# Splitting the embedding dot products into high and low float32r parts, with smaller one-hot groups and shared SBUF buffers

A Trainium2 kernel in raw Bass, reviewed for correctness before it was run.

## The reference

~~~python
import numpy as np
import jax
import jax.numpy as jnp
def _softmax(x, axis=-1):
    return jax.nn.softmax(x, axis=axis)
def _gelu(x):
    return jax.nn.gelu(x, approximate=True)
def _silu(x):
    return jax.nn.silu(x)
def _sigmoid(x):
    return jax.nn.sigmoid(x)
def _layernorm(x, axis=-1, eps=1e-05):
    m = jnp.mean(x, axis=axis, keepdims=True)
    v = jnp.var(x, axis=axis, keepdims=True)
    return (x - m) / jnp.sqrt(v + eps)
def _scatter_add(tgt, idx, src, axis=0):
    return tgt.at[idx].add(src)
def _segment_sum(src, seg, n):
    return jax.ops.segment_sum(src, seg, n)
kernel_name = 'mk_dlrm_tower_d1_rec_r8_786a94'
def setup_inputs(seed: int=0):
    np.random.seed(seed)
    _w = jnp.asarray
    def _rec_inputs():
        import jax
        import jax.numpy as jnp
        _tk = jax.random.key(seed)
        dense_ctx = jax.random.normal(jax.random.fold_in(_tk, 190), (2048, 16), jnp.float32)
        ids = jnp.stack([jax.random.randint(jax.random.fold_in(_tk, 200 + f), (2048,), 0, v, jnp.int32) for f, v in enumerate([12500, 12500, 125000, 12500, 1000, 1250, 1250, 12500, 1250, 12500, 1250, 1250, 12500, 1000, 1250, 12500, 1250, 12500, 1000, 1000, 1250, 1000, 1000, 1000, 1250, 1250, 1250])], axis=1)
        tbl_0 = 0.05 * jax.random.normal(jax.random.fold_in(_tk, 500 + 0), (12500, 128), jnp.float32)
        tbl_1 = 0.05 * jax.random.normal(jax.random.fold_in(_tk, 500 + 1), (12500, 128), jnp.float32)
        tbl_2 = 0.05 * jax.random.normal(jax.random.fold_in(_tk, 500 + 2), (125000, 128), jnp.float32)
        tbl_3 = 0.05 * jax.random.normal(jax.random.fold_in(_tk, 500 + 3), (12500, 128), jnp.float32)
        tbl_4 = 0.05 * jax.random.normal(jax.random.fold_in(_tk, 500 + 4), (1000, 128), jnp.float32)
        tbl_5 = 0.05 * jax.random.normal(jax.random.fold_in(_tk, 500 + 5), (1250, 128), jnp.float32)
        tbl_6 = 0.05 * jax.random.normal(jax.random.fold_in(_tk, 500 + 6), (1250, 128), jnp.float32)
        tbl_7 = 0.05 * jax.random.normal(jax.random.fold_in(_tk, 500 + 7), (12500, 128), jnp.float32)
        tbl_8 = 0.05 * jax.random.normal(jax.random.fold_in(_tk, 500 + 8), (1250, 128), jnp.float32)
        tbl_9 = 0.05 * jax.random.normal(jax.random.fold_in(_tk, 500 + 9), (12500, 128), jnp.float32)
        tbl_10 = 0.05 * jax.random.normal(jax.random.fold_in(_tk, 500 + 10), (1250, 128), jnp.float32)
        tbl_11 = 0.05 * jax.random.normal(jax.random.fold_in(_tk, 500 + 11), (1250, 128), jnp.float32)
        tbl_12 = 0.05 * jax.random.normal(jax.random.fold_in(_tk, 500 + 12), (12500, 128), jnp.float32)
        tbl_13 = 0.05 * jax.random.normal(jax.random.fold_in(_tk, 500 + 13), (1000, 128), jnp.float32)
        tbl_14 = 0.05 * jax.random.normal(jax.random.fold_in(_tk, 500 + 14), (1250, 128), jnp.float32)
        tbl_15 = 0.05 * jax.random.normal(jax.random.fold_in(_tk, 500 + 15), (12500, 128), jnp.float32)
        tbl_16 = 0.05 * jax.random.normal(jax.random.fold_in(_tk, 500 + 16), (1250, 128), jnp.float32)
        tbl_17 = 0.05 * jax.random.normal(jax.random.fold_in(_tk, 500 + 17), (12500, 128), jnp.float32)
        tbl_18 = 0.05 * jax.random.normal(jax.random.fold_in(_tk, 500 + 18), (1000, 128), jnp.float32)
        tbl_19 = 0.05 * jax.random.normal(jax.random.fold_in(_tk, 500 + 19), (1000, 128), jnp.float32)
        tbl_20 = 0.05 * jax.random.normal(jax.random.fold_in(_tk, 500 + 20), (1250, 128), jnp.float32)
        tbl_21 = 0.05 * jax.random.normal(jax.random.fold_in(_tk, 500 + 21), (1000, 128), jnp.float32)
        tbl_22 = 0.05 * jax.random.normal(jax.random.fold_in(_tk, 500 + 22), (1000, 128), jnp.float32)
        tbl_23 = 0.05 * jax.random.normal(jax.random.fold_in(_tk, 500 + 23), (1000, 128), jnp.float32)
        tbl_24 = 0.05 * jax.random.normal(jax.random.fold_in(_tk, 500 + 24), (1250, 128), jnp.float32)
        tbl_25 = 0.05 * jax.random.normal(jax.random.fold_in(_tk, 500 + 25), (1250, 128), jnp.float32)
        tbl_26 = 0.05 * jax.random.normal(jax.random.fold_in(_tk, 500 + 26), (1250, 128), jnp.float32)
        _rk = jax.random.fold_in(_tk, 7)
        W_top1 = 0.0521996 * jax.random.normal(jax.random.fold_in(_tk, 801), (367, 512), jnp.float32)
        W_top2 = 0.0441942 * jax.random.normal(jax.random.fold_in(_tk, 802), (512, 256), jnp.float32)
        W_top3 = 0.0625 * jax.random.normal(jax.random.fold_in(_tk, 803), (256, 1), jnp.float32)
        b_top1 = jnp.zeros((512,), jnp.float32)
        b_top2 = jnp.zeros((256,), jnp.float32)
        return (dense_ctx, ids, tbl_0, tbl_1, tbl_2, tbl_3, tbl_4, tbl_5, tbl_6, tbl_7, tbl_8, tbl_9, tbl_10, tbl_11, tbl_12, tbl_13, tbl_14, tbl_15, tbl_16, tbl_17, tbl_18, tbl_19, tbl_20, tbl_21, tbl_22, tbl_23, tbl_24, tbl_25, tbl_26, W_top1, b_top1, W_top2, b_top2, W_top3)
    dense_ctx, ids, tbl_0, tbl_1, tbl_2, tbl_3, tbl_4, tbl_5, tbl_6, tbl_7, tbl_8, tbl_9, tbl_10, tbl_11, tbl_12, tbl_13, tbl_14, tbl_15, tbl_16, tbl_17, tbl_18, tbl_19, tbl_20, tbl_21, tbl_22, tbl_23, tbl_24, tbl_25, tbl_26, W_top1, b_top1, W_top2, b_top2, W_top3 = _rec_inputs()
    def _L0_rec_setup():
        import jax, jax.numpy as jnp
        import numpy as np
        def _tri_indices(num_feas):
            return np.array([i * num_feas + j for j in range(1, num_feas) for i in range(j)], dtype=np.int32)
        key = jax.random.key(seed)
        batch, num_feas, embed_dim = (2048, 27, 128)
        inputs = jax.random.normal(key, (batch, num_feas, embed_dim), dtype=jnp.float32)
        return {'inputs': inputs, 'num_feas': num_feas}
    _L0_rec_all = _L0_rec_setup()
    _L0_rec_in = {k: v for k, v in _L0_rec_all.items() if k in ()}
    del _L0_rec_all
    return {'dense_ctx': dense_ctx, 'ids': ids, 'tbl_0': tbl_0, 'tbl_1': tbl_1, 'tbl_2': tbl_2, 'tbl_3': tbl_3, 'tbl_4': tbl_4, 'tbl_5': tbl_5, 'tbl_6': tbl_6, 'tbl_7': tbl_7, 'tbl_8': tbl_8, 'tbl_9': tbl_9, 'tbl_10': tbl_10, 'tbl_11': tbl_11, 'tbl_12': tbl_12, 'tbl_13': tbl_13, 'tbl_14': tbl_14, 'tbl_15': tbl_15, 'tbl_16': tbl_16, 'tbl_17': tbl_17, 'tbl_18': tbl_18, 'tbl_19': tbl_19, 'tbl_20': tbl_20, 'tbl_21': tbl_21, 'tbl_22': tbl_22, 'tbl_23': tbl_23, 'tbl_24': tbl_24, 'tbl_25': tbl_25, 'tbl_26': tbl_26, 'W_top1': W_top1, 'b_top1': b_top1, 'W_top2': W_top2, 'b_top2': b_top2, 'W_top3': W_top3}
def reference(dense_ctx, ids, tbl_0, tbl_1, tbl_2, tbl_3, tbl_4, tbl_5, tbl_6, tbl_7, tbl_8, tbl_9, tbl_10, tbl_11, tbl_12, tbl_13, tbl_14, tbl_15, tbl_16, tbl_17, tbl_18, tbl_19, tbl_20, tbl_21, tbl_22, tbl_23, tbl_24, tbl_25, tbl_26, W_top1, b_top1, W_top2, b_top2, W_top3):
    import jax
    import jax.numpy as jnp
    def _L0_rec_ref(inputs, num_feas):
        import jax, jax.numpy as jnp
        import numpy as np
        def _tri_indices(num_feas):
            return np.array([i * num_feas + j for j in range(1, num_feas) for i in range(j)], dtype=np.int32)
        dot = jnp.einsum('bnd,bmd->bnm', inputs, inputs)
        idx = jnp.asarray(_tri_indices(num_feas))
        flat = dot.reshape(inputs.shape[0], num_feas * num_feas)
        return flat[:, idx]
    e = jnp.stack([tbl_0[ids[:, 0]], tbl_1[ids[:, 1]], tbl_2[ids[:, 2]], tbl_3[ids[:, 3]], tbl_4[ids[:, 4]], tbl_5[ids[:, 5]], tbl_6[ids[:, 6]], tbl_7[ids[:, 7]], tbl_8[ids[:, 8]], tbl_9[ids[:, 9]], tbl_10[ids[:, 10]], tbl_11[ids[:, 11]], tbl_12[ids[:, 12]], tbl_13[ids[:, 13]], tbl_14[ids[:, 14]], tbl_15[ids[:, 15]], tbl_16[ids[:, 16]], tbl_17[ids[:, 17]], tbl_18[ids[:, 18]], tbl_19[ids[:, 19]], tbl_20[ids[:, 20]], tbl_21[ids[:, 21]], tbl_22[ids[:, 22]], tbl_23[ids[:, 23]], tbl_24[ids[:, 24]], tbl_25[ids[:, 25]], tbl_26[ids[:, 26]]], axis=1)
    z = _L0_rec_ref(e, 27)
    z = z.reshape(z.shape[0], -1)
    h = jnp.concatenate([z, dense_ctx], axis=1)
    h = jnp.maximum(h @ W_top1 + b_top1, 0.0)
    h = jnp.maximum(h @ W_top2 + b_top2, 0.0)
    y = h @ W_top3
    return y
_drawn_inputs = setup_inputs
def setup_inputs(seed=0):
    import zlib
    import numpy as np
    out = dict(_drawn_inputs(seed))
    spreads = {'b_top1': (0.0, 0.1), 'b_top2': (0.0, 0.1)}
    factors = {}
    for name, (base, spread) in spreads.items():
        noise = np.random.default_rng([zlib.crc32(name.encode()), seed]).standard_normal(out[name].shape)
        drawn = base * np.exp(spread * noise) if base else spread * noise
        out[name] = jnp.asarray(drawn.astype(out[name].dtype))
    for name, factor in factors.items():
        out[name] = (out[name] * factor).astype(out[name].dtype)
    return out
~~~

## The kernel before

This version passed the check below.

~~~python
from contextlib import ExitStack
import concourse.bass as bass
from concourse import mybir
P = 128
F32 = mybir.dt.float32
F32R = mybir.dt.float32r
I32 = mybir.dt.int32
ONE_HOT = (4, 13, 18, 19, 20, 21, 22, 23, 24)
ROWS_PER_CHUNK = 125
ALU = mybir.AluOpType
ACT = mybir.ActivationFunctionType
def dlrm_tower(nc, dense, ids, idsT, tables, w1, b1, w2, b2, w3, y):
    B, FEATS = ids.shape
    D = tables[0].shape[1]
    DENSE = dense.shape[1]
    H1, H2 = w2.shape
    FLAT = w1.shape[0]
    PAIRS = FEATS * (FEATS - 1) // 2
    assert D == P and FLAT == PAIRS + DENSE
    TILE = P
    TT = 4
    BLOCK = TILE * TT
    BLOCKS = B // BLOCK
    ROWS = 32
    J = P // ROWS
    G = BLOCK // J
    GT = TILE // J
    N = FEATS - 1
    PER_BANK = 4
    GATHERED = [f for f in range(FEATS) if f not in ONE_HOT]
    GF = len(GATHERED)
    QUADS = -(-GF // PER_BANK)
    HALF = BLOCK // 2
    HT = HALF // TILE
    O = len(ONE_HOT)
    R = ROWS_PER_CHUNK
    CHUNKS = [tables[f].shape[0] // R for f in ONE_HOT]
    MAXC = max(CHUNKS)
    GROUP = MAXC // 2
    SLOTS = 4
    GH = 2 * O
    O_FIRST = (O + 1) // 2
    STEPS = O + HT * QUADS
    STAGES = 4
    assert all(tables[f].shape[0] == R * c and c % 2 == 0 for f, c in zip(ONE_HOT, CHUNKS))
    assert 2 * GH % SLOTS == 0 and 2 * STEPS % 2 == 0
    UNIT = 2 * PER_BANK
    UNITS = GT // UNIT
    ZB = -(-N // PER_BANK)
    KC = -(-FLAT // P)
    C1 = H1 // P
    C2 = H2 // P
    def quad(q):
        return GATHERED[q * PER_BANK:(q + 1) * PER_BANK]
    assert all(quad(q)[-1] - quad(q)[0] == len(quad(q)) - 1 for q in range(QUADS))
    def group_chunks(o, i):
        return range(i * CHUNKS[o] // 2, (i + 1) * CHUNKS[o] // 2)
    def one_hot_step(o):
        return o if o < O_FIRST else o + QUADS
    def quad_step(t, q):
        return O_FIRST + q if t == 0 else O + QUADS + q
    ctx = ExitStack()
    with ctx:
        def sb(name, shape, dt=F32):
            return ctx.enter_context(nc.sbuf_tensor(name, shape, dt))
        def ps(name, shape):
            return ctx.enter_context(nc.psum_tensor(name, shape, F32))
        def sem(name):
            return ctx.enter_context(nc.semaphore(name))
        idx = sb("idx", [P, TT, FEATS], I32)
        emb = sb("emb", [P, 2, GF, D])
        tbl_parts = sb("tbl_parts", [R, 2, sum(CHUNKS), D], F32R)
        ids_rows = sb("ids_rows", [R, O, HALF], I32)
        one_hot = sb("one_hot", [R, SLOTS, GROUP, HALF], F32R)
        row_i = sb("row_i", [R, MAXC], I32)
        row_of = sb("row_of", [R, MAXC])
        embT = sb("embT", [P, 2, TILE, ROWS])
        gram = sb("gram", [P, N, G])
        flat = sb("flat", [P, J, FLAT])
        flatT = sb("flatT", [P, KC, BLOCK])
        h1T = sb("h1T", [P, C1, BLOCK])
        h2T = sb("h2T", [P, C2, BLOCK])
        y_sb = sb("y_sb", [1, BLOCK])
        w1_sb = sb("w1_sb", [P, KC, H1])
        w2_sb = sb("w2_sb", [P, C1, H2])
        w3_sb = sb("w3_sb", [P, C2])
        b1_sb = sb("b1_sb", [P, C1])
        b2_sb = sb("b2_sb", [P, C2])
        ident = sb("ident", [P, P])
        gram_flat = gram[0:R, :, :].rearrange("p n g -> p (n g)")
        stage = [gram_flat[:, 0:MAXC * D], gram_flat[:, MAXC * D:2 * MAXC * D],
                 h1T[0:R, :, :].rearrange("p c n -> p (c n)")[:, 0:MAXC * D],
                 flatT[0:R, :, :].rearrange("p c n -> p (c n)")[:, 0:MAXC * D]]
        part_at = [sum(CHUNKS[:o]) for o in range(O)]
        embT_ps = [ps(f"embT_ps{i}", [P, 512]) for i in range(2)]
        gram_ps = [ps(f"gram_ps{i}", [P, 2, 512]) for i in range(2)]
        late_ps = [ps(f"late_ps{i}", [P, 512]) for i in range(2)]
        ident_zeroed = sem("ident_zeroed")
        ident_ready = sem("ident_ready")
        pad_zeroed = sem("pad_zeroed")
        weights_loaded = sem("weights_loaded")
        idx_loaded = [sem(f"idx_loaded{t}") for t in range(TT)]
        gathered = [[sem(f"gathered{b}_{q}") for q in range(QUADS)] for b in range(2)]
        gather_allowed = sem("gather_allowed")
        turned = sem("turned")
        rows_numbered = sem("rows_numbered")
        row_of_ready = sem("row_of_ready")
        staged = [sem(f"staged{i}") for i in range(STAGES)]
        high_ready = sem("high_ready")
        low_ready = sem("low_ready")
        ids_loaded = [sem(f"ids_loaded{o}") for o in range(O)]
        one_hot_built = sem("one_hot_built")
        one_hot_used = sem("one_hot_used")
        embT_ready = sem("embT_ready")
        dotted = sem("dotted")
        gram_ready = sem("gram_ready")
        z_turned = sem("z_turned")
        flat_ready = sem("flat_ready")
        dense_loaded = sem("dense_loaded")
        flat_turned = sem("flat_turned")
        flatT_ready = sem("flatT_ready")
        h1_summed = sem("h1_summed")
        h1_ready = sem("h1_ready")
        h2_summed = sem("h2_summed")
        h2_ready = sem("h2_ready")
        y_summed = sem("y_summed")
        y_ready = sem("y_ready")
        y_stored = sem("y_stored")
        block = ctx.enter_context(nc.Block())
        def each_block(eng, body):
            body(0)
            with eng.Fori(1, BLOCKS) as s:
                body(s)
        def first(s):
            return isinstance(s, int) and s == 0
        @block.sync
        def _(sp):
            def load_idx(s, t):
                if not first(s):
                    sp.wait_ge(turned, QUADS * (TT * (s - 1) + t + 1))
                sp.dma_start(idx[:, t, :], ids[bass.ds(s * BLOCK + t * TILE, TILE), :]).then_inc(idx_loaded[t], 16)
            def load_ids(s, half):
                for o, f in enumerate(ONE_HOT):
                    if not (first(s) and half == 0):
                        sp.wait_ge(one_hot_built, GH * (2 * s + half - 1) + 2 * (o + 1))
                    src = idsT[f:f + 1, bass.ds(s * BLOCK + half * HALF, HALF)].to_broadcast([R, HALF])
                    sp.dma_start(ids_rows[:, o, :], src).then_inc(ids_loaded[o], 16)
            def load_dense(s):
                if not first(s):
                    sp.wait_ge(flat_turned, KC * s)
                src = dense[bass.ds(s * BLOCK, BLOCK), :].rearrange("(g j) f -> g j f", j=J)
                sp.dma_start(flat[:, :, PAIRS:FLAT], src).then_inc(dense_loaded, 16)
            load_idx(0, 0)
            load_ids(0, 0)
            for t in range(1, TT):
                load_idx(0, t)
            for k in range(KC):
                rows = min(P, FLAT - k * P)
                sp.dma_start(w1_sb[0:rows, k, :], w1[k * P:k * P + rows, :]).then_inc(weights_loaded, 16)
            sp.dma_start(w2_sb[:, :, :], w2.rearrange("(k p) n -> p k n", p=P)).then_inc(weights_loaded, 16)
            sp.dma_start(w3_sb[:, :], w3).then_inc(weights_loaded, 16)
            sp.dma_start(b1_sb[:, :], b1).then_inc(weights_loaded, 16)
            sp.dma_start(b2_sb[:, :], b2).then_inc(weights_loaded, 16)
            load_dense(0)
            load_ids(0, 1)
            with sp.Fori(1, BLOCKS) as s:
                for half in range(2):
                    for t in range(half * HT, (half + 1) * HT):
                        load_idx(s, t)
                    load_ids(s, half)
                load_dense(s)
        @block.gpsimd
        def _(pool):
            pool.memset(ident[:, :], 0.0).then_inc(ident_zeroed, 1)
            pool.wait_ge(ident_zeroed, 1)
            pool.affine_select(out=ident[:, :], in_=ident[:, :], compare_op=ALU.not_equal, fill=1.0, base=0,
                               pattern=[[-1, P]], channel_multiplier=1).then_inc(ident_ready, 1)
            pool.iota(row_i[:, :], pattern=[[R, MAXC]], base=0, channel_multiplier=1).then_inc(rows_numbered, 1)
            def gathers(s):
                for t in range(TT):
                    pool.wait_ge(idx_loaded[t], 16 * (s + 1))
                    for q in range(QUADS):
                        if not (first(s) and t < 2):
                            pool.wait_ge(turned, QUADS * (TT * s + t - 2) + q + 1)
                        pool.sem_inc(gather_allowed, 1)
                        for i, f in enumerate(quad(q)):
                            pool.indirect_dma_start(
                                emb[:, t % 2, q * PER_BANK + i, :], None, tables[f][:, :],
                                bass.IndirectOffsetOnAxis(ap=idx[:, t, f:f + 1], axis=0),
                            ).then_inc(gathered[t % 2][q], 16)
            each_block(pool, gathers)
        @block.tensor
        def _(pe):
            pe.wait_ge(ident_ready, 1)
            pe.wait_ge(pad_zeroed, 2)
            def bank_free(s, half, step):
                if not (first(s) and half == 0 and step < 2):
                    pe.wait_ge(embT_ready, STEPS * (2 * s + half) + step - 1)
            def read_one_hot(s, half, o):
                step = one_hot_step(o)
                bank_free(s, half, step)
                out = embT_ps[(half * STEPS + step) % 2][:, 0:HALF]
                if first(s) and half == 0:
                    pe.wait_ge(low_ready, o + 1)
                for i in range(2):
                    k = 2 * o + i
                    pe.wait_ge(one_hot_built, GH * (2 * s + half) + k + 1)
                    for c, chunk in enumerate(group_chunks(o, i)):
                        for part in range(2):
                            last = pe.matmul(out, tbl_parts[:, part, part_at[o] + chunk, :],
                                             one_hot[:, (half * GH + k) % SLOTS, c, :],
                                             start=(chunk == 0 and part == 0),
                                             stop=(chunk == CHUNKS[o] - 1 and part == 1))
                    last.then_inc(one_hot_used, 1)
            def turn(s, t):
                half = t // HT
                for q in range(QUADS):
                    step = quad_step(t % HT, q)
                    pe.wait_ge(gathered[t % 2][q], 16 * len(quad(q)) * (2 * s + t // 2 + 1))
                    bank_free(s, half, step)
                    for i in range(len(quad(q))):
                        last = pe.transpose(embT_ps[(half * STEPS + step) % 2][:, i * P:(i + 1) * P],
                                            emb[:, t % 2, q * PER_BANK + i, :], ident[:, :])
                    last.then_inc(turned, 1)
            def dots(s, t):
                for u in range(UNITS):
                    if not (first(s) and t == 0 and u < 2):
                        pe.wait_ge(gram_ready, UNITS * (TT * s + t) + u - 1)
                    for i in range(UNIT):
                        c = (u * UNIT + i) * J
                        o = gram_ps[u % 2][:, i // PER_BANK, (i % PER_BANK) * J * N:(i % PER_BANK + 1) * J * N]
                        last = pe.matmul(o, embT[:, t % 2, c:c + J, :], embT[:, t % 2, c:c + J, 1:FEATS],
                                         start=True, stop=True)
                    last.then_inc(dotted, 1)
            def turn_dots(s):
                pe.wait_ge(gram_ready, UNITS * TT * (s + 1))
                if not first(s):
                    pe.wait_ge(y_ready, s)
                for z in range(ZB):
                    if z >= 2:
                        pe.wait_ge(flat_ready, ZB * s + z - 1)
                    for i, n in enumerate(range(z * PER_BANK, min(N, (z + 1) * PER_BANK))):
                        last = pe.transpose(late_ps[z % 2][:, i * P:(i + 1) * P], gram[:, n, :], ident[:, :])
                    last.then_inc(z_turned, 1)
            def turn_flat(s):
                pe.wait_ge(flat_ready, ZB * (s + 1))
                pe.wait_ge(dense_loaded, 16 * (s + 1))
                for k in range(KC):
                    rows = min(P, FLAT - k * P)
                    if k >= 2:
                        pe.wait_ge(flatT_ready, KC * s + k - 1)
                    for j in range(J):
                        last = pe.transpose(late_ps[(ZB + k) % 2][0:rows, j * P:(j + 1) * P],
                                            flat[:, j, k * P:k * P + rows], ident[:, :])
                    last.then_inc(flat_turned, 1)
            def layer1(s):
                pe.wait_ge(flatT_ready, KC * (s + 1))
                for c in range(C1):
                    if c >= 2:
                        pe.wait_ge(h1_ready, C1 * s + c - 1)
                    for k in range(KC):
                        rows = min(P, FLAT - k * P)
                        last = pe.matmul(late_ps[(ZB + KC + c) % 2][:, :], w1_sb[0:rows, k, c * P:(c + 1) * P],
                                         flatT[0:rows, k, :], start=(k == 0), stop=(k == KC - 1))
                    last.then_inc(h1_summed, 1)
            def layer2(s):
                pe.wait_ge(h1_ready, C1 * (s + 1))
                for c in range(C2):
                    for k in range(C1):
                        last = pe.matmul(late_ps[(ZB + KC + C1 + c) % 2][:, :], w2_sb[:, k, c * P:(c + 1) * P],
                                         h1T[:, k, :], start=(k == 0), stop=(k == C1 - 1))
                    last.then_inc(h2_summed, 1)
            def layer3(s):
                pe.wait_ge(h2_ready, C2 * (s + 1))
                for k in range(C2):
                    last = pe.matmul(late_ps[(ZB + KC + C1 + C2) % 2][0:1, :], w3_sb[:, k:k + 1], h2T[:, k, :],
                                     start=(k == 0), stop=(k == C2 - 1))
                last.then_inc(y_summed, 1)
            def body(s):
                for half in range(2):
                    for o in range(O_FIRST):
                        read_one_hot(s, half, o)
                    if half == 0 and not first(s):
                        turn_dots(s - 1)
                    turn(s, half * HT)
                    for o in range(O_FIRST, O):
                        read_one_hot(s, half, o)
                    turn(s, half * HT + 1)
                    if not first(s):
                        if half == 0:
                            turn_flat(s - 1)
                        else:
                            layer2(s - 1)
                    pe.wait_ge(embT_ready, STEPS * (2 * s + half + 1))
                    dots(s, half * HT)
                    dots(s, half * HT + 1)
                    if not first(s):
                        if half == 0:
                            layer1(s - 1)
                        else:
                            layer3(s - 1)
                if first(s):
                    pe.wait_ge(weights_loaded, 16 * (KC + 4))
            each_block(pe, body)
            turn_dots(BLOCKS - 1)
            turn_flat(BLOCKS - 1)
            layer1(BLOCKS - 1)
            layer2(BLOCKS - 1)
            layer3(BLOCKS - 1)
        @block.vector
        def _(dve):
            for b in range(2):
                dve.memset(embT[:, b, :, FEATS:ROWS], 0.0).then_inc(pad_zeroed, 1)
            dve.wait_ge(rows_numbered, 1)
            dve.tensor_copy(row_of[:, :], row_i[:, :]).then_inc(row_of_ready, 1)
            dve.wait_ge(row_of_ready, 1)
            def split_low(o):
                at = slice(part_at[o], part_at[o] + CHUNKS[o])
                raw = stage[o % STAGES][:, 0:CHUNKS[o] * D].rearrange("p (c d) -> p c d", d=D)
                dve.wait_ge(high_ready, o + 1)
                dve.tensor_tensor(tbl_parts[:, 1, at, :], raw, tbl_parts[:, 0, at, :].bitcast(F32),
                                  ALU.subtract).then_inc(low_ready, 1)
            def build(s, half, o):
                dve.wait_ge(ids_loaded[o], 16 * (2 * s + half + 1))
                for i in range(2):
                    k = 2 * o + i
                    if not (first(s) and half == 0 and k < SLOTS):
                        dve.wait_ge(one_hot_used, GH * (2 * s + half) + k - SLOTS + 1)
                    for c, chunk in enumerate(group_chunks(o, i)):
                        last = dve.tensor_scalar(one_hot[:, (half * GH + k) % SLOTS, c, :], ids_rows[:, o, :],
                                                 row_of[:, chunk:chunk + 1], None, ALU.is_equal)
                    last.then_inc(one_hot_built, 1)
            def copy_dots(s):
                if not first(s):
                    dve.wait_ge(flat_turned, KC * s)
                for z in range(ZB):
                    dve.wait_ge(z_turned, ZB * s + z + 1)
                    for i, n in enumerate(range(z * PER_BANK + 1, min(N, (z + 1) * PER_BANK) + 1)):
                        at = n * (n - 1) // 2
                        last = dve.tensor_copy(
                            flat[:, :, at:at + n],
                            late_ps[z % 2][:, i * P:(i + 1) * P].rearrange("p (j m) -> p j m", j=J)[:, :, 0:n])
                    last.then_inc(flat_ready, 1)
            def body(s):
                for half in range(2):
                    for o in range(O):
                        if half == 0 and o == O_FIRST and not first(s):
                            copy_dots(s - 1)
                        if first(s) and half == 0:
                            split_low(o)
                        build(s, half, o)
            each_block(dve, body)
            copy_dots(BLOCKS - 1)
        @block.scalar
        def _(act):
            def load_table(o):
                f = ONE_HOT[o]
                act.dma_start(stage[o % STAGES][:, 0:CHUNKS[o] * D].rearrange("p (c d) -> p c d", d=D),
                              tables[f].rearrange("(c p) d -> p c d", p=R)).then_inc(staged[o % STAGES], 16)
            def split_high(o):
                raw = stage[o % STAGES][:, 0:CHUNKS[o] * D].rearrange("p (c d) -> p c d", d=D)
                act.wait_ge(staged[o % STAGES], 16 * (o // STAGES + 1))
                act.copy(tbl_parts[:, 0, part_at[o]:part_at[o] + CHUNKS[o], :], raw).then_inc(high_ready, 1)
            def copy_one_hot(s, half, o):
                step = one_hot_step(o)
                act.wait_ge(one_hot_used, GH * (2 * s + half) + 2 * (o + 1))
                act.copy(embT[:, :, :, ONE_HOT[o]],
                         embT_ps[(half * STEPS + step) % 2][:, 0:HALF].rearrange("p (t c) -> p t c", t=HT),
                         ).then_inc(embT_ready, 1)
            def copy_turned(s, t):
                half = t // HT
                for q in range(QUADS):
                    step = quad_step(t % HT, q)
                    n = len(quad(q))
                    act.wait_ge(turned, QUADS * (TT * s + t) + q + 1)
                    act.copy(
                        embT[:, t % 2, :, quad(q)[0]:quad(q)[0] + n].rearrange("p c f -> p f c"),
                        embT_ps[(half * STEPS + step) % 2][:, 0:n * P].rearrange("p (f c) -> p f c", f=n),
                    ).then_inc(embT_ready, 1)
            def copy_gram(s, t):
                if t == 0 and not first(s):
                    act.wait_ge(z_turned, ZB * s)
                for u in range(UNITS):
                    act.wait_ge(dotted, UNITS * (TT * s + t) + u + 1)
                    g = t * GT + u * UNIT
                    for j in range(J):
                        rows = slice(j * ROWS, (j + 1) * ROWS)
                        src = gram_ps[u % 2][rows, :, 0:PER_BANK * J * N].rearrange(
                            "p b (g j n) -> p b g j n", g=PER_BANK, j=J)[:, :, :, j, :]
                        dst = gram[rows, :, g:g + UNIT].rearrange("p n (b g) -> p b g n", b=2)
                        last = act.copy(dst, src)
                    last.then_inc(gram_ready, 1)
            def copy_flat(s):
                for k in range(KC):
                    rows = min(P, FLAT - k * P)
                    act.wait_ge(flat_turned, KC * s + k + 1)
                    act.copy(flatT[0:rows, k, :], late_ps[(ZB + k) % 2][0:rows, :]).then_inc(flatT_ready, 1)
            def relu1(s):
                for c in range(C1):
                    act.wait_ge(h1_summed, C1 * s + c + 1)
                    act.activation(h1T[:, c, :], late_ps[(ZB + KC + c) % 2][:, :], ACT.Relu,
                                   bias=b1_sb[:, c:c + 1]).then_inc(h1_ready, 1)
            def relu2(s):
                for c in range(C2):
                    act.wait_ge(h2_summed, C2 * s + c + 1)
                    act.activation(h2T[:, c, :], late_ps[(ZB + KC + C1 + c) % 2][:, :], ACT.Relu,
                                   bias=b2_sb[:, c:c + 1]).then_inc(h2_ready, 1)
            def store(s):
                act.wait_ge(y_summed, s + 1)
                if not first(s):
                    act.wait_ge(y_stored, 16 * s)
                act.copy(y_sb[0:1, :].rearrange("a (g j) -> a j g", j=J),
                         late_ps[(ZB + KC + C1 + C2) % 2][0:1, :].rearrange("a (j g) -> a j g", j=J),
                         ).then_inc(y_ready, 1)
                act.wait_ge(y_ready, s + 1)
                act.dma_start(y[bass.ds(s * BLOCK, BLOCK), :].rearrange("n a -> a n"),
                              y_sb[0:1, :]).then_inc(y_stored, 16)
            def body(s):
                for half in range(2):
                    if not (first(s) and half == 0):
                        act.wait_ge(dotted, UNITS * HT * (2 * s + half))
                    for o in range(O_FIRST):
                        copy_one_hot(s, half, o)
                    copy_turned(s, half * HT)
                    for o in range(O_FIRST, O):
                        copy_one_hot(s, half, o)
                    copy_turned(s, half * HT + 1)
                    if not first(s):
                        if half == 0:
                            copy_flat(s - 1)
                        else:
                            relu2(s - 1)
                    if first(s) and half == 0:
                        act.wait_ge(low_ready, O)
                    copy_gram(s, half * HT)
                    copy_gram(s, half * HT + 1)
                    if not first(s):
                        if half == 0:
                            relu1(s - 1)
                        else:
                            store(s - 1)
                if first(s):
                    act.wait_ge(weights_loaded, 16 * (KC + 4))
            for o in range(STAGES):
                load_table(o)
            for o in range(O):
                split_high(o)
                if o >= 1 and o - 1 + STAGES < O:
                    act.wait_ge(low_ready, o)
                    load_table(o - 1 + STAGES)
            each_block(act, body)
            copy_flat(BLOCKS - 1)
            relu1(BLOCKS - 1)
            relu2(BLOCKS - 1)
            store(BLOCKS - 1)
            act.wait_ge(y_stored, 16 * BLOCKS)
def kernel(**inputs):
    import numpy as np
    import concourse.bacc as bacc
    from concourse.bass_utils import run_bass_kernel_spmd
    arrays = {name: np.ascontiguousarray(a) for name, a in inputs.items()}
    for name in ("b_top1", "b_top2", "W_top3"):
        arrays[name] = np.ascontiguousarray(arrays[name].reshape(-1, P).T)
    arrays["idsT"] = np.ascontiguousarray(arrays["ids"].T)
    nc = bacc.Bacc("TRN2", target_bir_lowering=False, num_devices=1)
    ap = {name: nc.dram_tensor(f"in_{name}", a.shape, mybir.dt.from_np(a.dtype), kind="ExternalInput").ap()
          for name, a in arrays.items()}
    feats = arrays["ids"].shape[1]
    y = nc.dram_tensor("out_y", (arrays["ids"].shape[0], 1), F32, kind="ExternalOutput").ap()
    dlrm_tower(nc, ap["dense_ctx"], ap["ids"], ap["idsT"], [ap[f"tbl_{f}"] for f in range(feats)], ap["W_top1"], ap["b_top1"],
               ap["W_top2"], ap["b_top2"], ap["W_top3"], y)
    r = run_bass_kernel_spmd(nc, [{f"in_{name}": a for name, a in arrays.items()}], core_ids=[0])
    return r.results[0]["out_y"]
~~~

## The change

The pairwise dot products now run as three float32r matmuls (high·high, high·low, low·high) on an `embT` that holds a rounded part and a remainder for every feature. One-hot lookups keep their two parts in separate halves of a PSUM bank, and DVE computes the remainder of the gathered features in `turned_low`. To pay for the doubled `embT`, one feature moves back to gathering, one-hot groups shrink to two chunks over six slots, id rows are loaded into four reused slots, `flat` shares memory with `h1T`, and `h2T` shares memory with `flatT`. The table split is also interleaved with the first half of block 0.

~~~diff
--- before.py
+++ after.py
@@ -4,9 +4,9 @@
 P = 128
 F32 = mybir.dt.float32
 F32R = mybir.dt.float32r
 I32 = mybir.dt.int32
-ONE_HOT = (4, 13, 18, 19, 20, 21, 22, 23, 24)
+ONE_HOT = (4, 13, 18, 19, 20, 21, 22, 23)
 ROWS_PER_CHUNK = 125
 ALU = mybir.AluOpType
 ACT = mybir.ActivationFunctionType
 def dlrm_tower(nc, dense, ids, idsT, tables, w1, b1, w2, b2, w3, y):
@@ -35,16 +35,20 @@
     O = len(ONE_HOT)
     R = ROWS_PER_CHUNK
     CHUNKS = [tables[f].shape[0] // R for f in ONE_HOT]
     MAXC = max(CHUNKS)
-    GROUP = MAXC // 2
-    SLOTS = 4
-    GH = 2 * O
-    O_FIRST = (O + 1) // 2
+    GROUP = 2
+    GROUPS = [c // GROUP for c in CHUNKS]
+    GROUP_AT = [sum(GROUPS[:o]) for o in range(O + 1)]
+    GH = GROUP_AT[O]
+    SLOTS = 6
+    ID_SLOTS = O // 2
+    O_FIRST = O // 2
+    O_AHEAD = 1
     STEPS = O + HT * QUADS
     STAGES = 4
-    assert all(tables[f].shape[0] == R * c and c % 2 == 0 for f, c in zip(ONE_HOT, CHUNKS))
-    assert 2 * GH % SLOTS == 0 and 2 * STEPS % 2 == 0
+    assert all(tables[f].shape[0] == R * c and c % GROUP == 0 for f, c in zip(ONE_HOT, CHUNKS))
+    assert 2 * GH % SLOTS == 0 and max(GROUPS) * O_AHEAD <= SLOTS
     UNIT = 2 * PER_BANK
     UNITS = GT // UNIT
     ZB = -(-N // PER_BANK)
     KC = -(-FLAT // P)
@@ -52,10 +56,8 @@
     C2 = H2 // P
     def quad(q):
         return GATHERED[q * PER_BANK:(q + 1) * PER_BANK]
     assert all(quad(q)[-1] - quad(q)[0] == len(quad(q)) - 1 for q in range(QUADS))
-    def group_chunks(o, i):
-        return range(i * CHUNKS[o] // 2, (i + 1) * CHUNKS[o] // 2)
     def one_hot_step(o):
         return o if o < O_FIRST else o + QUADS
     def quad_step(t, q):
         return O_FIRST + q if t == 0 else O + QUADS + q
@@ -69,25 +71,26 @@
             return ctx.enter_context(nc.semaphore(name))
         idx = sb("idx", [P, TT, FEATS], I32)
         emb = sb("emb", [P, 2, GF, D])
         tbl_parts = sb("tbl_parts", [R, 2, sum(CHUNKS), D], F32R)
-        ids_rows = sb("ids_rows", [R, O, HALF], I32)
+        ids_rows = sb("ids_rows", [R, ID_SLOTS, HALF], I32)
         one_hot = sb("one_hot", [R, SLOTS, GROUP, HALF], F32R)
         row_i = sb("row_i", [R, MAXC], I32)
         row_of = sb("row_of", [R, MAXC])
-        embT = sb("embT", [P, 2, TILE, ROWS])
+        embT = sb("embT", [P, 2, 2, TILE, ROWS], F32R)
         gram = sb("gram", [P, N, G])
-        flat = sb("flat", [P, J, FLAT])
         flatT = sb("flatT", [P, KC, BLOCK])
         h1T = sb("h1T", [P, C1, BLOCK])
-        h2T = sb("h2T", [P, C2, BLOCK])
         y_sb = sb("y_sb", [1, BLOCK])
         w1_sb = sb("w1_sb", [P, KC, H1])
         w2_sb = sb("w2_sb", [P, C1, H2])
         w3_sb = sb("w3_sb", [P, C2])
         b1_sb = sb("b1_sb", [P, C1])
         b2_sb = sb("b2_sb", [P, C2])
         ident = sb("ident", [P, P])
+        flat = h1T[:, :, :].rearrange("p c n -> p (c n)")[:, 0:J * FLAT].rearrange("p (j k) -> p j k", j=J)
+        h2T = flatT
+        embT_feats = embT[:, :, :, :, :].rearrange("p t k c f -> p t k f c")
         gram_flat = gram[0:R, :, :].rearrange("p n g -> p (n g)")
         stage = [gram_flat[:, 0:MAXC * D], gram_flat[:, MAXC * D:2 * MAXC * D],
                  h1T[0:R, :, :].rearrange("p c n -> p (c n)")[:, 0:MAXC * D],
                  flatT[0:R, :, :].rearrange("p c n -> p (c n)")[:, 0:MAXC * D]]
@@ -107,12 +110,13 @@
         row_of_ready = sem("row_of_ready")
         staged = [sem(f"staged{i}") for i in range(STAGES)]
         high_ready = sem("high_ready")
         low_ready = sem("low_ready")
-        ids_loaded = [sem(f"ids_loaded{o}") for o in range(O)]
+        ids_loaded = [sem(f"ids_loaded{i}") for i in range(ID_SLOTS)]
         one_hot_built = sem("one_hot_built")
         one_hot_used = sem("one_hot_used")
         embT_ready = sem("embT_ready")
+        embT_low_ready = sem("embT_low_ready")
         dotted = sem("dotted")
         gram_ready = sem("gram_ready")
         z_turned = sem("z_turned")
         flat_ready = sem("flat_ready")
@@ -140,15 +144,16 @@
                     sp.wait_ge(turned, QUADS * (TT * (s - 1) + t + 1))
                 sp.dma_start(idx[:, t, :], ids[bass.ds(s * BLOCK + t * TILE, TILE), :]).then_inc(idx_loaded[t], 16)
             def load_ids(s, half):
                 for o, f in enumerate(ONE_HOT):
-                    if not (first(s) and half == 0):
-                        sp.wait_ge(one_hot_built, GH * (2 * s + half - 1) + 2 * (o + 1))
+                    if not (first(s) and half == 0 and o < ID_SLOTS):
+                        sp.wait_ge(one_hot_built, GH * (2 * s + half - (o < ID_SLOTS)) +
+                                   GROUP_AT[(o - ID_SLOTS) % O + 1])
                     src = idsT[f:f + 1, bass.ds(s * BLOCK + half * HALF, HALF)].to_broadcast([R, HALF])
-                    sp.dma_start(ids_rows[:, o, :], src).then_inc(ids_loaded[o], 16)
+                    sp.dma_start(ids_rows[:, o % ID_SLOTS, :], src).then_inc(ids_loaded[o % ID_SLOTS], 16)
             def load_dense(s):
                 if not first(s):
-                    sp.wait_ge(flat_turned, KC * s)
+                    sp.wait_ge(h2_summed, C2 * s)
                 src = dense[bass.ds(s * BLOCK, BLOCK), :].rearrange("(g j) f -> g j f", j=J)
                 sp.dma_start(flat[:, :, PAIRS:FLAT], src).then_inc(dense_loaded, 16)
             load_idx(0, 0)
             load_ids(0, 0)
@@ -192,25 +197,33 @@
         @block.tensor
         def _(pe):
             pe.wait_ge(ident_ready, 1)
             pe.wait_ge(pad_zeroed, 2)
+            turned_steps = [quad_step(t, q) for t in range(HT) for q in range(QUADS)]
             def bank_free(s, half, step):
-                if not (first(s) and half == 0 and step < 2):
-                    pe.wait_ge(embT_ready, STEPS * (2 * s + half) + step - 1)
+                if first(s) and half == 0 and step < 2:
+                    return
+                before = (step - 2) % STEPS
+                behind = 2 * s + half - (step < 2)
+                if before in turned_steps:
+                    pe.wait_ge(embT_low_ready, HT * QUADS * behind + turned_steps.index(before) + 1)
+                else:
+                    pe.wait_ge(embT_ready, STEPS * behind + before + 1)
             def read_one_hot(s, half, o):
                 step = one_hot_step(o)
                 bank_free(s, half, step)
-                out = embT_ps[(half * STEPS + step) % 2][:, 0:HALF]
                 if first(s) and half == 0:
                     pe.wait_ge(low_ready, o + 1)
-                for i in range(2):
-                    k = 2 * o + i
+                for i in range(GROUPS[o]):
+                    k = GROUP_AT[o] + i
                     pe.wait_ge(one_hot_built, GH * (2 * s + half) + k + 1)
-                    for c, chunk in enumerate(group_chunks(o, i)):
+                    for c in range(GROUP):
+                        chunk = i * GROUP + c
                         for part in range(2):
-                            last = pe.matmul(out, tbl_parts[:, part, part_at[o] + chunk, :],
+                            last = pe.matmul(embT_ps[(half * STEPS + step) % 2][:, part * HALF:(part + 1) * HALF],
+                                             tbl_parts[:, part, part_at[o] + chunk, :],
                                              one_hot[:, (half * GH + k) % SLOTS, c, :],
-                                             start=(chunk == 0 and part == 0),
+                                             start=(chunk == 0 and part == 0), skip_group_check=True,
                                              stop=(chunk == CHUNKS[o] - 1 and part == 1))
                     last.then_inc(one_hot_used, 1)
             def turn(s, t):
                 half = t // HT
@@ -227,11 +240,14 @@
                     if not (first(s) and t == 0 and u < 2):
                         pe.wait_ge(gram_ready, UNITS * (TT * s + t) + u - 1)
                     for i in range(UNIT):
                         c = (u * UNIT + i) * J
+                        high, low = (embT[:, t % 2, part, c:c + J, :] for part in range(2))
+                        high_right, low_right = high[:, :, 1:FEATS], low[:, :, 1:FEATS]
                         o = gram_ps[u % 2][:, i // PER_BANK, (i % PER_BANK) * J * N:(i % PER_BANK + 1) * J * N]
-                        last = pe.matmul(o, embT[:, t % 2, c:c + J, :], embT[:, t % 2, c:c + J, 1:FEATS],
-                                         start=True, stop=True)
+                        pe.matmul(o, high, high_right, start=True, stop=False)
+                        pe.matmul(o, high, low_right, start=False, stop=False)
+                        last = pe.matmul(o, low, high_right, start=False, stop=True)
                     last.then_inc(dotted, 1)
             def turn_dots(s):
                 pe.wait_ge(gram_ready, UNITS * TT * (s + 1))
                 if not first(s):
@@ -291,8 +307,9 @@
                             turn_flat(s - 1)
                         else:
                             layer2(s - 1)
                     pe.wait_ge(embT_ready, STEPS * (2 * s + half + 1))
+                    pe.wait_ge(embT_low_ready, HT * QUADS * (2 * s + half + 1))
                     dots(s, half * HT)
                     dots(s, half * HT + 1)
                     if not first(s):
                         if half == 0:
@@ -309,9 +326,9 @@
             layer3(BLOCKS - 1)
         @block.vector
         def _(dve):
             for b in range(2):
-                dve.memset(embT[:, b, :, FEATS:ROWS], 0.0).then_inc(pad_zeroed, 1)
+                dve.memset(embT[:, b, :, :, FEATS:ROWS].bitcast(F32), 0.0).then_inc(pad_zeroed, 1)
             dve.wait_ge(rows_numbered, 1)
             dve.tensor_copy(row_of[:, :], row_i[:, :]).then_inc(row_of_ready, 1)
             dve.wait_ge(row_of_ready, 1)
             def split_low(o):
@@ -320,20 +337,32 @@
                 dve.wait_ge(high_ready, o + 1)
                 dve.tensor_tensor(tbl_parts[:, 1, at, :], raw, tbl_parts[:, 0, at, :].bitcast(F32),
                                   ALU.subtract).then_inc(low_ready, 1)
             def build(s, half, o):
-                dve.wait_ge(ids_loaded[o], 16 * (2 * s + half + 1))
-                for i in range(2):
-                    k = 2 * o + i
+                dve.wait_ge(ids_loaded[o % ID_SLOTS], 16 * (2 * (2 * s + half) + o // ID_SLOTS + 1))
+                for i in range(GROUPS[o]):
+                    k = GROUP_AT[o] + i
                     if not (first(s) and half == 0 and k < SLOTS):
                         dve.wait_ge(one_hot_used, GH * (2 * s + half) + k - SLOTS + 1)
-                    for c, chunk in enumerate(group_chunks(o, i)):
-                        last = dve.tensor_scalar(one_hot[:, (half * GH + k) % SLOTS, c, :], ids_rows[:, o, :],
+                    for c in range(GROUP):
+                        chunk = i * GROUP + c
+                        last = dve.tensor_scalar(one_hot[:, (half * GH + k) % SLOTS, c, :], ids_rows[:, o % ID_SLOTS, :],
                                                  row_of[:, chunk:chunk + 1], None, ALU.is_equal)
                     last.then_inc(one_hot_built, 1)
+            def turned_low(s, t):
+                half = t // HT
+                for q in range(QUADS):
+                    step = quad_step(t % HT, q)
+                    n = len(quad(q))
+                    f = slice(quad(q)[0], quad(q)[0] + n)
+                    dve.wait_ge(embT_ready, STEPS * (2 * s + half) + step + 1)
+                    dve.tensor_tensor(
+                        embT_feats[:, t % 2, 1, f, :],
+                        embT_ps[(half * STEPS + step) % 2][:, 0:n * P].rearrange("p (f c) -> p f c", f=n),
+                        embT_feats[:, t % 2, 0, f, :].bitcast(F32), ALU.subtract).then_inc(embT_low_ready, 1)
             def copy_dots(s):
                 if not first(s):
-                    dve.wait_ge(flat_turned, KC * s)
+                    dve.wait_ge(h2_summed, C2 * s)
                 for z in range(ZB):
                     dve.wait_ge(z_turned, ZB * s + z + 1)
                     for i, n in enumerate(range(z * PER_BANK + 1, min(N, (z + 1) * PER_BANK) + 1)):
                         at = n * (n - 1) // 2
@@ -343,17 +372,21 @@
                     last.then_inc(flat_ready, 1)
             def body(s):
                 for half in range(2):
                     for o in range(O):
-                        if half == 0 and o == O_FIRST and not first(s):
-                            copy_dots(s - 1)
                         if first(s) and half == 0:
                             split_low(o)
                         build(s, half, o)
+                        if o == O_FIRST - 1 + O_AHEAD:
+                            if half == 0 and not first(s):
+                                copy_dots(s - 1)
+                            turned_low(s, half * HT)
+                    turned_low(s, half * HT + 1)
             each_block(dve, body)
             copy_dots(BLOCKS - 1)
         @block.scalar
         def _(act):
+            SPLIT_AHEAD = 2
             def load_table(o):
                 f = ONE_HOT[o]
                 act.dma_start(stage[o % STAGES][:, 0:CHUNKS[o] * D].rearrange("p (c d) -> p c d", d=D),
                               tables[f].rearrange("(c p) d -> p c d", p=R)).then_inc(staged[o % STAGES], 16)
@@ -362,22 +395,21 @@
                 act.wait_ge(staged[o % STAGES], 16 * (o // STAGES + 1))
                 act.copy(tbl_parts[:, 0, part_at[o]:part_at[o] + CHUNKS[o], :], raw).then_inc(high_ready, 1)
             def copy_one_hot(s, half, o):
                 step = one_hot_step(o)
-                act.wait_ge(one_hot_used, GH * (2 * s + half) + 2 * (o + 1))
-                act.copy(embT[:, :, :, ONE_HOT[o]],
-                         embT_ps[(half * STEPS + step) % 2][:, 0:HALF].rearrange("p (t c) -> p t c", t=HT),
+                act.wait_ge(one_hot_used, GH * (2 * s + half) + GROUP_AT[o + 1])
+                act.copy(embT_feats[:, :, :, ONE_HOT[o], :],
+                         embT_ps[(half * STEPS + step) % 2][:, :].rearrange("p (k t c) -> p t k c", k=2, t=HT),
                          ).then_inc(embT_ready, 1)
             def copy_turned(s, t):
                 half = t // HT
                 for q in range(QUADS):
                     step = quad_step(t % HT, q)
                     n = len(quad(q))
                     act.wait_ge(turned, QUADS * (TT * s + t) + q + 1)
-                    act.copy(
-                        embT[:, t % 2, :, quad(q)[0]:quad(q)[0] + n].rearrange("p c f -> p f c"),
-                        embT_ps[(half * STEPS + step) % 2][:, 0:n * P].rearrange("p (f c) -> p f c", f=n),
-                    ).then_inc(embT_ready, 1)
+                    act.copy(embT_feats[:, t % 2, 0, quad(q)[0]:quad(q)[0] + n, :],
+                             embT_ps[(half * STEPS + step) % 2][:, 0:n * P].rearrange("p (f c) -> p f c", f=n),
+                             ).then_inc(embT_ready, 1)
             def copy_gram(s, t):
                 if t == 0 and not first(s):
                     act.wait_ge(z_turned, ZB * s)
                 for u in range(UNITS):
@@ -418,13 +450,17 @@
             def body(s):
                 for half in range(2):
                     if not (first(s) and half == 0):
                         act.wait_ge(dotted, UNITS * HT * (2 * s + half))
-                    for o in range(O_FIRST):
+                    for o in range(O):
+                        if first(s) and half == 0:
+                            if o + SPLIT_AHEAD < O:
+                                split_high(o + SPLIT_AHEAD)
                         copy_one_hot(s, half, o)
-                    copy_turned(s, half * HT)
-                    for o in range(O_FIRST, O):
-                        copy_one_hot(s, half, o)
+                        if first(s) and half == 0 and o + STAGES < O:
+                            load_table(o + STAGES)
+                        if o == O_FIRST - 1:
+                            copy_turned(s, half * HT)
                     copy_turned(s, half * HT + 1)
                     if not first(s):
                         if half == 0:
                             copy_flat(s - 1)
@@ -442,13 +478,10 @@
                 if first(s):
                     act.wait_ge(weights_loaded, 16 * (KC + 4))
             for o in range(STAGES):
                 load_table(o)
-            for o in range(O):
+            for o in range(SPLIT_AHEAD):
                 split_high(o)
-                if o >= 1 and o - 1 + STAGES < O:
-                    act.wait_ge(low_ready, o)
-                    load_table(o - 1 + STAGES)
             each_block(act, body)
             copy_flat(BLOCKS - 1)
             relu1(BLOCKS - 1)
             relu2(BLOCKS - 1)
~~~

## The check

The check is the build for the chip, then a run in the instruction-level simulator with its race detector on. The run must end, and the outputs must be finite and agree with the reference within bounds. The ways it can end:

A. it passes
B. a data race: two accesses to the same memory (SBUF, PSUM or DRAM) that nothing orders, a PSUM bank conflict among them
C. a semaphore race: a wait that different increments can meet, or an increment or clear that is not ordered with a wait and can change what the wait sees
D. deadlock or hang: instructions wait on each other for ever, whether the build finds the cycle, the simulator stops, or the run times out
E. NaN or inf turns up in an output or on the way
F. wrong values: finite, but they differ from the reference by more than the check allows
G. a read of memory that was never written or still holds another tile's data, or an access out of bounds
H. the build refuses the kernel: no space, an operand or instruction that the hardware rules do not allow, or a check of the builder such as low-precision accumulation
I. the chip stops the program with an error

## The review, before the run

Constants: O=8, CHUNKS=[8,8,8,8,10,8,8,8], GROUP_AT=[0,4,8,12,16,21,25,29,33], GH=33, QUADS=5, STEPS=18, BLOCKS=4.

**Least trusted: `flat` on top of `h1T`, which is also `stage[2]`.**
- `flat` is now columns 0..1467 of `h1T`. `stage[2]` is columns 0..1279 of `h1T` on partitions 0..124.
- `load_dense(0)` writes `flat[:, :, PAIRS:FLAT]`, which is columns 351–366, 718–733, 1085–1100 and 1452–1467. Its only guard is `if not first(s): sp.wait_ge(h2_summed, C2 * s)`, so block 0 has no wait of its own.
- The last wait ahead of it in the SP stream is in `load_ids(0, 0)` at o=7: `one_hot_built >= GROUP_AT[4] = 16`. DVE has then passed `split_low(0..3)`, so the first use of `stage[2]` (o=2) is finished.
- `stage[2]` is used again for o=6. ACT issues `load_table(o + STAGES)` after `copy_one_hot(0, 0, 2)`, writing 8·128 = 1024 columns. ACT then reads them in `split_high(6)` and DVE in `split_low(6)`.
- Nothing on ACT, DVE or PE before those points waits on `dense_loaded`. Nothing on SP waits for `staged[2]`, `high_ready` or `low_ready`.
- So the dense DMA and the table-6 DMA write columns 351–366 and 718–733 of partitions 0..124 unordered. The dense write is also unordered with both reads of the staged table.
- Either block 0 loses dense values, or chunks 2 and 5 of feature 22's table are corrupted. Separate issuing queues give no order; the Trainium skill's DMA page says only a completion semaphore does.
- The old kernel had a separate `flat`, so its unguarded first load was harmless.

**Later trips of the aliases: safe.** `load_dense(s)` and `copy_dots(s)` wait for `h2_summed >= 2s`, after layer 2 has read `h1T`. `relu1` follows `copy_flat`, which waits for every `flat_turned`. `relu2` writes `flatT` only after layer 1, and the next `copy_flat` follows layer 3.

**Other stages: safe.** `load_table(4..7)` follows `one_hot_used`, which PE gives only after `low_ready >= o+1`. ACT waits for `low_ready >= O` before writing `gram`.

**One-hot slots: safe.** 66 % 6 = 0, and the wait `k - SLOTS + 1` matches the reuse distance. The id slots wait for the previous user's build, and DVE's targets 16·(2·(2s+half)+o//4+1) match the loads.

**embT PSUM banks: safe.** `bank_free` waits on `embT_low_ready` after a turned step, otherwise on `embT_ready`. DVE reads only after ACT's copy. ACT's `dotted` wait protects `embT` across halves, transitively for DVE too.

**Deadlock: none found.** In the first half, `build(4)` needs `one_hot_used >= 15`, and PE gives 16 after o=3. `turned_low` then frees the banks for `turn`. `split_high(4)` is issued at o=2, ahead of `split_low(4)`. At s≥1, `turn_dots` precedes `turn`, matching `copy_dots` before `turned_low`. SP's wait on `h2_summed` comes after every load that block needs.

**Accumulation: safe.** Only the first one-hot matmul has `start`. It clears the whole bank's bits, so the low half's first write overwrites. The three gram matmuls of each group finish before the next `start`.

**Space.** About 209,952 bytes per partition against roughly 212,992; the old kernel used about 209,680. PSUM uses 8 banks.

**Build doubts.** The pad is memset through `.bitcast(F32)` and then read as float32r, so a check on producer rounding could object. The moving width of 4·26 is even. Shapes of `copy_one_hot` agree.

**Numerics.** Dropping low·low is negligible.

Chances: A 4%, B 85%, C 1%, D 1%, E 1%, F 3%, G 1%, H 4%, I 0%.

Forecast: B

## The result

The version failed with a data race.

~~~text
RaceCondition: Single-core race (core 0)
WRITE(h1T) without proper synchronization with prior op WRITE(h1T) that updates staged2 to 32, but this WRITE only waited on staged2 >= 16. Both are SDMA packets (numbered per (queue, engine) ring, over the whole run, in the order their producers registered them): prior is packets on HWDGE queue of Activation (qActDynamicHW) engines 0,1,2,3,4 (#6 on engine 0); current is packets on HWDGE queue of SP (qSPDynamicHW) engines 0,1,2,3,4,5,6,7,8,9,10,11,12,13,14,15 (#19 on engine 0): different DMA queues, and nothing but a waited semaphore orders packets across queues. Remedy: wait the earlier DMA's [cut]
Prior Instruction I-3956 : ACT DMACopy out=[dt.float32@h1T_set:[[2048, 125], [128, 8], [1, 128]]] in=[dt.float32@in_tbl_22_set:[[128, 125], [16000, 8], [1, 128]]] queue=qActDynamicHW mode=Copy oob_is_err=True cce_op=AluOpType.bypass single_packet=False ant_dge_precooked=True  update:S[staged2]+=16
Current Instruction I-75 :  SP DMACopy out=[dt.float32@h1T_set+351:[[2048, 128], [367, 4], [1, 16]]] in=[dt.float32@in_dense_ctx_set:[[16, 512], [1, 1], [1, 16]]] queue=qSPDynamicHW mode=Copy oob_is_err=True cce_op=AluOpType.bypass single_packet=False ant_dge_precooked=False  update:S[dense_loaded]+=16
~~~

## The repair

A later version passed the same check. Against the failing version:

~~~diff
--- before.py
+++ after.py
@@ -166,8 +166,9 @@
             sp.dma_start(w3_sb[:, :], w3).then_inc(weights_loaded, 16)
             sp.dma_start(b1_sb[:, :], b1).then_inc(weights_loaded, 16)
             sp.dma_start(b2_sb[:, :], b2).then_inc(weights_loaded, 16)
+            load_ids(0, 1)
+            sp.wait_ge(low_ready, O)
             load_dense(0)
-            load_ids(0, 1)
             with sp.Fori(1, BLOCKS) as s:
                 for half in range(2):
                     for t in range(half * HT, (half + 1) * HT):
~~~

## Why

The change makes one piece of SBUF serve two users at the start of the run. `flat` is now a view of `h1T` (`flat = h1T[:, :, :].rearrange(...)`), and `stage[2]` is also a view of `h1T`, on partitions 0 to 124. In the earlier kernel `flat` was its own tensor, so its first load needed no wait.

**The two DMAs.** The prior instruction writes `in_tbl_22` to `h1T` with pattern `[[2048, 125], [128, 8], [1, 128]]`. Feature 22 is `ONE_HOT[6]`, so this is `load_table(6)` into `stage[6 % 4]`, the second load of that stage. It raises `staged2` from 16 to 32. It covers columns 0 to 1023.

The current instruction writes `in_dense_ctx` at offset 351, which is `PAIRS`, from the start of `dense`. That is `load_dense(0)`. Its four runs start at columns 351, 718, 1085 and 1452. The first two, 351–366 and 718–733, lie inside the staged table, in its chunks 2 and 5.

**What SP had waited for.** In `load_dense`, the wait `sp.wait_ge(h2_summed, C2 * s)` is skipped when `first(s)`. The last wait before it in SP's stream is in `load_ids(0, 0)` at o=7: `one_hot_built >= GROUP_AT[4]`, which is 16. That proves DVE has built the one-hot features o=0 to 3, hence passed `split_low(2)`, hence that ACT had seen `staged2 >= 16`. It proves nothing about o=6. This is the message's "only waited on staged2 >= 16" against an update "to 32".

ACT issues `load_table(6)` after `copy_one_hot` at o=2, inside the first half, and waits for nothing from `dense_loaded`. The two writes are on different queues and neither side waits for the other. By the code, the reads in `split_high(6)` and `split_low(6)` are unordered with the dense write too. The report names only the pair of writes.

**The repair.** By the code, the line `sp.wait_ge(low_ready, O)` is enough to remove the race. `split_low(6)` brings `low_ready` to 7. It runs after `high_ready >= 7`, which `split_high(6)` gives after `staged2 >= 32`. So `low_ready >= 8` comes after the table DMA and both reads of the staged bytes, and o=6 is the last feature that uses `stage[2]`. The wait is on a semaphore that the last reader raises when it completes, so this is a cure and not a silenced check. A count of 7 would be enough for this buffer.

**The move.** Putting `load_ids(0, 1)` first has a second effect. Its waits run up to `GH + GROUP_AT[4]`, which is 49. DVE runs `split_low(7)` before the build that brings `one_hot_built` to 33, so `low_ready` should already be 8 when SP reaches the new wait. The move may therefore order the dense load by itself.

The wait alone, at the old place, also looks sufficient and free of deadlock. Of SP's loads, `split_low(7)` needs the id rows from `load_ids(0, 0)` and, through `turned_low(0, 0)`, the indices from `load_idx(0, 0)`; all of these are issued earlier. With that wait in place, the move keeps the second half's id loads from queueing behind the wait. No run of either half alone is shown.

The repair touches nothing else in the change. The float32r products, one-hot slots, id slots, `h2T` on `flatT` and the pad memset all stand in the version that passed.

The evidence does not settle which half of the repair the detector relied on, nor what values the failing version would have produced.

## On a chip

It could do harm: the Trainium skill's page "DMA: Bandwidth & Descriptors" says that DMAs are not ordered across queues or engines and that only a waited completion semaphore orders them. By the code, the dense values of block 0 could be overwritten by table rows, or parts of chunks 2 and 5 of feature 22's table by dense values, with finite wrong results. Whether the bytes collide depends on timing, and no chip run is shown.

## The review in hindsight

The forecast and the cause were both right: the tool named the same two DMAs, `load_table(6)` and `load_dense(0)`, on `h1T`.

The step that decided it was to list every view of `h1T`, find the third one in the unchanged `stage` list, and then ask what SP had waited for at block 0. The review gave a number: "`one_hot_built >= GROUP_AT[4] = 16`. DVE has then passed `split_low(0..3)`, so the first use of `stage[2]` (o=2) is finished." That implies the tool's `staged2 >= 16`. It then showed that the second use, at o=6, lies outside that guarantee.

It also separated the first trip from the later ones, where `h2_summed` does guard the alias.

One sentence is too strong: "Either block 0 loses dense values, or chunks 2 and 5 of feature 22's table are corrupted" leaves out the timing in which the dense write lands after `split_low(6)` has read, where nothing is lost. The race is there all the same, and no other flaw shows. The places it called safe stayed unchanged in the version that passed, and its build doubts about the pad memset did not come true.

## What to carry to other kernels

When a buffer is folded onto another, list every view of the shared memory, including start-up staging views in lines that the change does not touch, and order each pair of users. Look hardest at first-trip branches such as `if not first(s)`: a load that needed no wait with its own buffer may need one once the buffer is shared. When a staging slot is loaded more than once, check that the wait covers the last load and its last reader, not only the first. DMAs issued from different engines get no order from the time at which they are issued.
